# A change to a kernel

A Trainium2 kernel in raw Bass. Each change is traced through the code before it is run; then its result is given, and at the end why.

## The inputs

The reference program's inputs, by name, type and shape:

~~~text
L0_attn_x: float32 [8, 512, 256]
L0_attn_Wq: float32 [256, 1024]
L0_attn_Wkv: float32 [256, 512]
L0_attn_Wo: float32 [1024, 256]
L0_attn_bo: float32 [256]
L0_ffn_ln_gamma: float32 [256]
L0_ffn_ln_beta: float32 [256]
L0_ffn_fc1_q: int32 [256, 1024]
L0_ffn_fc1_scales: float32 [2, 1024]
L0_ffn_fc1_bias: float32 [1024]
L0_ffn_fc2_q: int32 [1024, 256]
L0_ffn_fc2_scales: float32 [8, 256]
L0_ffn_fc2_bias: float32 [256]
L1_attn_Wq: float32 [1024, 256]
L1_attn_Wk: float32 [256, 256]
L1_attn_Wv: float32 [256, 256]
L1_attn_Wo: float32 [256, 1024]
L1_ffn_q_w: float32 [256, 256]
L1_ffn_q_b: float32 [256]
L1_ffn_k_w: float32 [256, 128]
L1_ffn_k_b: float32 [128]
L1_ffn_v_w: float32 [256, 128]
L1_ffn_v_b: float32 [128]
L1_ffn_o_w: float32 [256, 256]
L1_ffn_o_b: float32 [256]
L1_ffn_router_w: float32 [256, 8]
L1_ffn_router_b: float32 [8]
L1_ffn_w1: float32 [8, 256, 512]
L1_ffn_b1: float32 [8, 512]
L1_ffn_w2: float32 [8, 512, 256]
L1_ffn_b2: float32 [8, 256]
~~~

## The kernel

This version passes the check below. Parts that the changes do not touch are left out, as marked.

~~~python
from contextlib import ExitStack
import numpy as np
import concourse.bass as bass
from concourse import mybir
F32 = mybir.dt.float32
F32R = mybir.dt.float32r
I32 = mybir.dt.int32
ACT = mybir.ActivationFunctionType
ALU = mybir.AluOpType
AX = mybir.AxisListType
P = 128
BATCH, SEQ, D = 8, 512, 256
TT = SEQ // P
KD = D // P
HEADS, KVH, HD = 16, 4, 64
GRP = HEADS // KVH
PAIRS = HEADS // 2
INNER = HEADS * HD
HALF = HD // 2
EPS = 1e-5
def gated_hold(nc_sem):
    def hold(eng, semaphore, value):
        eng.wait_ge(semaphore, value)
        eng.sem_inc(nc_sem, 1)
# ... lines 25 to 28 left out
        for sem, order in ((ahead_sem, ahead), (main_sem, main)):
# ... lines 30 to 34 left out
        for sem, count in self.starts:
            eng.sem_inc(sem, count)
    def sem(self, key):
        return self.where[key][0]
    def at(self, seq, *key):
        sem, pos, per = self.where[key]
        i, offset = seq
        return sem, i * per + (per * (offset + 1) + pos)
FIRST = (0, -1)
def shift(seq, n):
    return seq[0], seq[1] + n
# ... lines 46 to 65 left out
def turns(eng, run_steps, ahead, order, before_loop=None):
# ... lines 67 to 72 left out
def attention(nc, const, x_in, x_out, w_q, w_kv, w_o, out_bias, rope_tab, decay_tab, softmax, name):
    ctx = ExitStack()
    with ctx:
        sb = lambda n, s, dt=F32: ctx.enter_context(nc.sbuf_tensor(f"{name}_{n}", s, dt))
        sem = lambda n: ctx.enter_context(nc.semaphore(f"{name}_{n}"))
        ident = const["ident"]
        KVW = KVH * HD
        HH = HEADS // 2
# ... lines 81 to 87 left out
        xb = sb("xb", [P, TT, D])
# ... lines 89 to 100 left out
        if softmax:
            probs = sb("probs", [P, 2, TT, SEQ])
            rs = sb("rs", [P, HEADS, TT])
            ri = sb("ri", [P, TT, HEADS])
            mx = sb("mx", [P, HEADS, TT])
            rrep = sb("rrep", [P, SEQ])
        else:
            dec = sb("dec", [P, HEADS, SEQ])
        if softmax:
            ot = sb("ot", [P, SEQ])
        ath, atl = (sb(n, [P, PAIRS, SEQ], F32R) for n in ("ath", "atl"))
        r = sb("r", [P, 2, D])
        st6, mv, vare, rstd = sb("st6", [P, 2, 6]), sb("mv", [P, 2, 2]), sb("vare", [P, 2, 1]), sb("rstd", [P, 2, 1])
        ps_s = ctx.enter_context(nc.psum_tensor(f"{name}_ps_s", [P, 4, SEQ], F32))
        if softmax:
            ps_p = ctx.enter_context(nc.psum_tensor(f"{name}_ps_p", [P, 2, SEQ], F32))
        MISC = 2 if softmax else 4
        ps_m = ctx.enter_context(nc.psum_tensor(f"{name}_ps_m", [P, MISC, SEQ], F32))
# ... lines 119 to 129 left out
        stored = [sem(f"stored{s}") for s in range(2)]
        hold = gated_hold(const["held"])
        units = [("Q", 1, t) for t in range(TT)] + [("Q", 0, t) for t in range(TT)] + [("KV", t) for t in range(TT)]
        turned = lambda u: [("QT",) + u[1:] + (b,) for b in range(2)] if u[0] == "Q" else [("KT", u[1], b) for b in range(2)]
        pe_o, dve_o, act_o, pool_o = [], [], [], []
        def project(u):
            pe_o.append(u)
            dve_o.append(("ROT",) + u)
            if u[0] == "KV":
                dve_o.append(("VC", u[1]))
            pool_o.extend((n,) + u for n in (("Y0", "Y1", "HI", "LO") if not HI_ACT else ("Y0", "Y1", "LO")))
            if HI_ACT:
                act_o.append(("HI",) + u)
        def turn_over(u):
            pe_o.extend(turned(u))
            act_o.extend(("C",) + k for k in turned(u))
# ... lines 146 to 149 left out
        for unit, (at, back) in plan.items():
# ... lines 151 to 192 left out
        S = {}
        ahead = {}
# ... lines 195 to 197 left out
        pe_s, dve_s, act_s, pool_s = (S[n] for n in ("tensor", "vector", "scalar", "gpsimd"))
        misc = [k for k in pe_o if k[0] not in ("S", "P")]
        misc = [k[:2] if k[0] == "A" else k for k in misc if k[0] != "A" or k[2] == 0]
        bank = {k: n % MISC for n, k in enumerate(misc)}
# ... lines 202 to 208 left out
        own = lambda i, key: (i[0], i[1] + 1) if is_ahead(key) else i
# ... lines 210 to 228 left out
        with nc.Block() as block:
# ... lines 230 to 346 left out
            def _(dve):
                dve_s.start(dve)
                def split_weights(n):
                    raw, hi, lo = raw_and_parts()[n]
                    if n == 1 and softmax:
                        dve.wait_ge(weights_in[1], 16)
                        keys = raw.rearrange("p (k n) -> p k n", k=KD)[:, :, 0:KVW]
# ... lines 354 to 369 left out
                            op = vv.tensor_copy(xth[:, k, :], ps_m[:, bank["T", k], :])
# ... lines 371 to 373 left out
                            op = vv.tensor_tensor(xtl[:, k, :], ps_m[:, bank["T", k], :], xth[:, k, :].bitcast(F32), ALU.subtract)
# ... lines 375 to 397 left out
                            op = vv.tensor_copy(v[:, 0, t, :], ps_m[:, bank["KV", t], KVW:2 * KVW])
# ... lines 399 to 434 left out
                                op = vv.tensor_tensor(atl[:, p, :], ps_m[:, bank["A", p], :], ath[:, p, :].bitcast(F32), ALU.subtract)
# ... lines 436 to 438 left out
                            op = vv.tensor_tensor(ot[:, :], ps_m[:, bank["A", p], :], rrep[:, :], ALU.mult)
# ... lines 440 to 445 left out
                            op = vv.tensor_tensor(r[:, t % 2, :], ps_m[:, bank["W", t], 0:D], xb[:, t, :], ALU.add)
# ... lines 447 to 461 left out
            def _(act):
# ... lines 463 to 471 left out
                def steps(i, run):
                    for key in run:
                        kind, j = key[0], own(i, key)
                        if kind == "C":
# ... lines 476 to 479 left out
                            if k[0] == "QT":
                                half = k[1]
                                if t == 0 and b == 0:
                                    act.wait_ge(*pe_s.at(shift(j, -1), "S", HH * half + HH - 1, 3))
                                op = nc.scalar.copy(qs[:, HH * half + 4 * b:HH * half + 4 * b + 4, P * t:P * t + P], src)
                            else:
                                if t == 0 and b == 0:
                                    act.wait_ge(*pe_s.at(shift(j, -1), "S", HEADS - 1, 3))
# ... lines 488 to 490 left out
                        elif kind == "X":
                            h, t = key[1:]
                            act.wait_ge(*dve_s.at(j, "M", h, t))
                            if t == 0:
                                act.wait_ge(*(pe_s.at(j, "P", h - 2, TT - 1) if h >= 2 else pe_s.at(shift(j, -1), "P", h + HEADS - 2, TT - 1)))
                                act.wait_ge(*dve_s.at(shift(j, -1), "I", h))
                            op = nc.scalar.activation(probs[:, h % 2, t, :], ps_s[:, t, :], ACT.Exp, bias=mx[:, h, t:t + 1], scale=1.0,
                                                      accum_out=rs[:, h, t:t + 1])
                        elif kind == "E":
# ... lines 500 to 502 left out
                            act.wait_ge(*pe_s.at(shift(j, offset), "A", p, TT - 1))
                            op = nc.scalar.copy(weights_of(h, c), ps_p[:, c % 2, :])
                        elif kind == "RC":
                            p = key[1]
                            if softmax:
                                act.wait_ge(*pe_s.at(j, "R", p))
                                act.wait_ge(*(dve_s.at(j, "O", p - 1) if p else dve_s.at(shift(j, -1), "O", PAIRS - 1)))
                                op = nc.scalar.copy(rrep[:, :], ps_m[:, bank["R", p], :])
                            else:
                                act.wait_ge(*pe_s.at(j, "A", p, TT - 1))
                                act.wait_ge(*pe_s.at(shift(j, -1), "W", TT - 1))
# ... lines 514 to 517 left out
            def _(pool):
                pool_s.start(pool)
                def steps(i, run):
                    for key in run:
                        kind, j = key[0], own(i, key)
                        u = key[1:]
                        if kind in ("Y0", "Y1", "HI", "LO"):
                            heads, rows, stack = rows_of(u)
                            half = lambda n, c: rt[:, n, 0:heads * HD].rearrange("p (h c d) -> p h c d", c=2, d=HALF)[:, :, c, :]
# ... lines 527 to 556 left out
def softmax_attention(nc, const, x_in, x_out, inverse, w_q, w_kv, w_o, out_bias, rope_tab, name):
    ctx = ExitStack()
    with ctx:
        sb = lambda n, s, dt=F32: ctx.enter_context(nc.sbuf_tensor(f"{name}_{n}", s, dt))
        sem = lambda n: ctx.enter_context(nc.semaphore(f"{name}_{n}"))
        ident = const["ident"]
        KVW = KVH * HD
        HH = HEADS // 2
# ... lines 565 to 567 left out
        woh, wol = (sb(n, [P, PAIRS, D], F32R) for n in ("woh", "wol"))
        bias = sb("bias", [P, D])
        rope = sb("rope", [P, TT, 2, HD])
        xc, xb = sb("xc", [P, TT, D]), sb("xb", [P, TT, D])
        xth, xtl = (sb(n, [P, KD, SEQ], F32R) for n in ("xth", "xtl"))
        rt = sb("rt", [P, 2, HH * HD])
        st = sb("st", [P, 2, HH * 2 * HD])
        kst = sb("kst", [P, TT, KVH * 2 * HD])
        qs = sb("qs", [P, HEADS, SEQ], F32R)
        ks = sb("ks", [P, 2, KVH, SEQ], F32R)
        v = sb("v", [P, 2, TT, KVW])
        pt = sb("pt", [P, RING, TT, SEQ])
# ... lines 580 to 588 stand in the diff
        weights_in, hi_split, weights_split = [sem(f"weights_in{n}") for n in range(3)], sem("hi_split"), sem("weights_split")
# ... lines 590 to 603 stand in the diff
            assert 0 <= at < 2 * ROUND, (at, keys)
            if at < ROUND:
# ... lines 606 to 659 stand in the diff
            if eng != "sync":
                S[eng] = Steps(sem(f"{eng}_ahead"), sem(f"{eng}_main"), ahead[eng], [k for k in order[eng] if k not in ahead_keys[eng]])
        pe_s, dve_s, act_s, pool_s = (S[n] for n in ENGINES[:4])
        misc = [k[:2] if k[0] == "W" else k for k in order["tensor"] if k[0] not in ("S", "P", "A") and not (k[0] == "W" and k[2])]
        bank = {k: n % 2 for n, k in enumerate(misc)}
        emptied = {"T": lambda k: (dve_s, ("XL", k[1])), "KV": lambda k: (dve_s, ("VC", k[1])), "Q": lambda k: (dve_s, ("ROT",) + k),
                   "QT": lambda k: (act_s, ("C",) + k), "KT": lambda k: (act_s, ("C",) + k), "W": lambda k: (dve_s, ("F", k[1]))}
        units = [k for k in order["tensor"] if k[0] in ("Q", "KV")]
        st_place = {("HI",) + k: n % 2 for n, k in enumerate(u for u in units if u[0] == "Q")}
        rt_place = {("ROT",) + k: 0 for k in units}
# ... lines 670 to 672 left out
        def bank_before(j, n):
            for m in range(n - 1, -1, -1):
                if s_bank(m) == s_bank(n):
                    return (j, "X", m // 4, m % 4)
            m = max(m for m in range(ROUND) if s_bank(m) == s_bank(n))
            return (shift(j, -1), "X", m // 4, m % 4)
        nq, nkv, no = KD * INNER, KD * 2 * KVW, PAIRS * D
        pt_line = pt[:, :, :, :].rearrange("p r c n -> p (r c n)")
        late = probs[:, 1, :, :].rearrange("p t n -> p (t n)")
        raw_and_parts = ((pt_line[:, nkv:nkv + nq], wqh, wql), (pt_line[:, 0:nkv], wkh, wkl), (late[:, 0:no], woh, wol))
        flat = lambda x: x[:, :, :].rearrange("p k n -> p (k n)")
        def rows_of(u):
            heads = HH if u[0] == "Q" else KVH
            stack = st[:, st_place[("HI",) + u], :] if u[0] == "Q" else kst[:, u[1], :]
            return heads, rt[:, 0, 0:heads * HD].rearrange("p (h d) -> p h d", d=HD), stack.rearrange("p (h d) -> p h d", d=2 * HD)
# ... lines 688 to 695 stand in the diff
                def step(i, index, key):
                    kind = key[0]
                    if kind == "LX":
# ... lines 699 to 706 stand in the diff
                        for b in range(2):
# ... lines 708 to 734 stand in the diff
                        step((i, 0), i, key)
                for key in order["sync"]:
                    if key[0] != "LX":
                        step((BATCH - 2, 0), BATCH - 2, key)
# ... lines 739 to 746 stand in the diff
                pe_s.start(pe)
                def steps(i, run):
                    in_misc = [x for x in misc if x in run or x + (0,) in run]
                    for key in run:
                        kind, j = key[0], own(i, key)
                        product = key[:2] if kind == "W" else key
                        if product in bank:
                            m = ps_m[:, bank[product], :]
                        if product in bank and (kind != "W" or key[2] == 0):
# ... lines 756 to 764 left out
                        elif kind in ("Q", "KV"):
                            t = key[-1]
                            pe.wait_ge(weights_split, 2 if kind == "Q" else 1)
# ... lines 768 to 773 left out
                        elif kind == "QT":
                            half, t, b = key[1:]
                            u = ("Q", half, t)
                            pe.wait_ge(*pool_s.at(j, "LO", *u))
                            for a in range(4):
                                at = 2 * HD * (4 * b + a)
                                last = nc.tensor.transpose(m[:, P * a:P * a + P], st[:, st_place[("HI",) + u], at:at + 2 * HD], ident[:, :])
                        elif kind == "KT":
                            at = 2 * HD * key[1]
                            pe.wait_ge(*pool_s.at(j, "LO", "KV", TT - 1))
                            for t in range(TT):
                                last = nc.tensor.transpose(m[:, P * t:P * t + P], kst[:, t, at:at + 2 * HD], ident[:, :])
# ... lines 786 to 793 stand in the diff
                            pe.wait_ge(*act_s.at(*bank_before(j, n)))
                            for b in range(2):
                                last = nc.tensor.matmul(ps_s[:, s_bank(n), :], qs[:, h, P * t:P * t + P], ks[:, b, g, :], start=(b == 0), stop=(b == 1))
                        elif kind == "P":
                            h, c = key[1:]
                            if c == 0:
                                pe.wait_ge(*act_s.at(j, "X", h, 3))
                            ph, pc, seq = (h, c - 2, j) if c >= 2 else (h - 1, c + 2, j) if h else (HEADS - 1, c + 2, shift(j, -1))
                            pe.wait_ge(*(dve_s if pc % 2 == 0 else act_s).at(seq, "E", ph, pc))
                            for t in range(TT):
                                last = nc.tensor.transpose(ps_p[:, c % 2, P * t:P * t + P], probs[:, h % 2, t, P * c:P * c + P], ident[:, :])
                        elif kind == "A":
                            p, c = key[1:]
                            g = 2 * p // GRP
                            if c == 0:
                                pe.wait_ge(*pool_s.at(j, "VV", g // 3))
                                pe.wait_ge(*(dve_s.at(j, "O", p - 1) if p else dve_s.at(shift(j, -1), "O", PAIRS - 1)))
                            pe.wait_ge(*(act_s if c % 2 else dve_s).at(j, "E", 2 * p + 1, c))
# ... lines 812 to 814 left out
                        elif kind == "W":
# ... lines 816 to 818 left out
                            pe.wait_ge(*pool_s.at(j, "OL", PAIRS - 1 if part else PAIRS // 2 - 1))
# ... lines 820 to 825 left out
            def _(dve):
                own = owner("vector")
                dve_s.start(dve)
                vv = nc.vector
                def split_weights(n):
                    raw, hi, lo = raw_and_parts[n]
                    if n == 1:
                        dve.wait_ge(weights_in[1], 16)
                        keys = raw.rearrange("p (k n) -> p k n", k=KD)[:, :, 0:KVW]
                        vv.tensor_scalar(keys, keys, HD ** -0.5, None, ALU.mult).then_inc(keys_scaled, 1)
                    dve.wait_ge(hi_split, (2, 1, 3)[n])
                    vv.tensor_tensor(flat(lo), raw, flat(hi).bitcast(F32), ALU.subtract).then_inc(weights_split, 1)
                split_weights(1)
                def steps(i, run):
                    rot = [k for k in run if k[0] == "ROT"]
                    for key in run:
# ... lines 842 to 846 left out
                        if kind == "XH":
                            k = key[1]
                            dve.wait_ge(*pe_s.at(j, "T", k))
                            if k == 0:
                                dve.wait_ge(*pe_s.at(shift(j, -1), "Q", 1, TT - 1))
                            op = vv.tensor_copy(xth[:, k, :], ps_m[:, bank["T", k], :])
# ... lines 853 to 855 left out
                            op = vv.tensor_tensor(xtl[:, k, :], ps_m[:, bank["T", k], :], xth[:, k, :].bitcast(F32), ALU.subtract)
                        elif kind == "ROT":
# ... lines 858 to 861 left out
                            for seq, k in last_use(i, rot, key, rt_place, ahead["vector"], order["vector"]):
                                dve.wait_ge(*pool_s.at(seq, "LO", *k[1:]))
# ... lines 864 to 867 left out
                        elif kind == "VC":
                            t = key[1]
                            dve.wait_ge(*pe_s.at(j, "KV", t))
                            dve.wait_ge(*pool_s.at(shift(j, -1), "VV", 1))
                            op = vv.tensor_copy(v[:, 0, t, :], ps_m[:, bank["KV", t], KVW:2 * KVW])
                        elif kind == "M":
                            h, t = key[1:]
                            dve.wait_ge(*pe_s.at(j, "S", h, t))
                            if t == 0:
                                dve.wait_ge(*act_s.at(shift(j, -1), "X", h, TT - 1))
                            op = vv.tensor_reduce(out=mx[:, h, t:t + 1], in_=ps_s[:, s_bank(4 * h + t), :], axis=AX.X, op=ALU.max, negate=True)
                        elif kind == "I":
                            h = key[1]
                            dve.wait_ge(*act_s.at(j, "X", h, TT - 1))
                            op = vv.reciprocal(ri[:, h, :], rs[:, h, :])
                        elif kind == "E":
                            h, c = key[1:]
                            dve.wait_ge(*pe_s.at(j, "P", h, c))
                            offset, p = pairs_before(h)
                            dve.wait_ge(*pe_s.at(shift(j, offset), "A", p, c))
                            op = vv.tensor_copy(weights_of(h, c), ps_p[:, c % 2, :])
                        elif kind == "O":
# ... lines 890 to 908 stand in the diff
                            op = vv.bn_aggr(mv[:, t % 2, :], st6[:, t % 2, :])
# ... lines 910 to 916 stand in the diff
            def _(act):
                own = owner("scalar")
                act_s.start(act)
                def hi_weights(n):
                    act.wait_ge(weights_in[n], 16)
# ... lines 922 to 927 left out
                def steps(i, run):
                    for key in run:
                        kind, j = key[0], own(i, key)
                        if kind == "C":
                            k = key[1:]
                            act.wait_ge(*pe_s.at(j, *k))
                            if k[0] == "QT":
                                half, t, b = k[1:]
                                if t == 0 and b == 0:
                                    act.wait_ge(*pe_s.at(shift(j, -1), "S", HH * half + HH - 1, 3))
                                op = nc.scalar.copy(qs[:, HH * half + 4 * b:HH * half + 4 * b + 4, P * t:P * t + P], ps_m[:, bank[k], :].rearrange("p (a s) -> p a s", s=P))
                            else:
                                g = k[1]
                                act.wait_ge(*pe_s.at(shift(j, -1), "S", GRP * g + GRP - 1, 3))
                                op = nc.scalar.copy(ks[:, 0, g, :], ps_m[:, bank[k], :])
                        elif kind == "X":
                            h, t = key[1:]
                            act.wait_ge(*dve_s.at(j, "M", h, t))
                            if t == 0:
                                act.wait_ge(*(pe_s.at(j, "P", h - 2, TT - 1) if h >= 2 else pe_s.at(shift(j, -1), "P", h + HEADS - 2, TT - 1)))
                                act.wait_ge(*dve_s.at(shift(j, -1), "I", h))
                            op = nc.scalar.activation(probs[:, h % 2, t, :], ps_s[:, s_bank(4 * h + t), :], ACT.Exp, bias=mx[:, h, t:t + 1], scale=1.0,
                                                      accum_out=rs[:, h, t:t + 1])
                        elif kind == "E":
# ... lines 952 to 954 left out
                            act.wait_ge(*pe_s.at(shift(j, offset), "A", p, c))
# ... lines 956 to 959 left out
            def _(pool):
                own = owner("gpsimd")
                pool_s.start(pool)
                def steps(i, run):
                    hi = [k for k in run if k in st_place]
                    for key in run:
                        kind, j = key[0], own(i, key)
                        u = key[1:]
                        if kind in ("Y0", "Y1", "HI", "LO"):
                            heads, rows, stack = rows_of(u)
                            half = lambda n, c: rt[:, n, 0:heads * HD].rearrange("p (h c d) -> p h c d", c=2, d=HALF)[:, :, c, :]
# ... lines 971 to 985 left out
                        elif kind == "VV":
                            part = slice(0, 3 * HD) if key[1] == 0 else slice(3 * HD, KVW)
                            hold(pool, *pe_s.at(shift(j, -1), "A", PAIRS - 1 if key[1] else PAIRS - 3, TT - 1))
                            hold(pool, *dve_s.at(j, "VC", TT - 1))
                            op = nc.gpsimd.tensor_copy(v[:, 1, :, part], v[:, 0, :, part])
                        elif kind == "XB":
                            hold(pool, xb_loaded, 16 * j[0] + (16 * j[1] + 16))
                            hold(pool, bias_in, 16)
                            op = nc.gpsimd.tensor_tensor(xb[:, :, :], xb[:, :, :], bias[:, :].unsqueeze(1).broadcast_to([P, TT, D]), ALU.add)
                        elif kind == "OH":
                            p = key[1]
# ... lines 997 to 1007 stand in the diff
                            op = nc.gpsimd.tensor_scalar(vare[:, t % 2, :], mv[:, t % 2, 1:2], EPS, None, ALU.add)
                        elif kind == "RSTD":
                            t = key[1]
                            hold(pool, *pool_s.at(j, "EPS", t))
                            hold(pool, *(dve_s.at(j, "N", t - 2) if t >= 2 else dve_s.at(shift(j, -1), "N", t + 2)))
                            op = nc.gpsimd.tensor_tensor(rstd[:, t % 2, :], vare[:, t % 2, :], const["minus_half"][:, :], ALU.pow)
                        op.then_inc(pool_s.sem(key), 1)
                turns(pool, steps, ahead["gpsimd"], order["gpsimd"])
def quantized_ffn(nc, const, x_in, x_out, gamma_beta, q1, s1, b1, q2, s2, b2, name):
    F = q1.shape[1]
    FT = F // P
    ctx = ExitStack()
    with ctx:
        sb = lambda n, s, dt=F32: ctx.enter_context(nc.sbuf_tensor(f"{name}_{n}", s, dt))
        sem = lambda n: ctx.enter_context(nc.semaphore(f"{name}_{n}"))
# ... lines 1023 to 1031 left out
        xb = sb("xb", [P, TT, D])
# ... lines 1033 to 1038 left out
        st6, st6x = sb("st6", [P, 2, 6]), sb("st6x", [P, TT, 6])
        mv, mvx = sb("mv", [P, 2, 2]), sb("mvx", [P, TT, 2])
        vare, varex = sb("vare", [P, 2, 1]), sb("varex", [P, TT, 1])
        rstd, rstdx = sb("rstd", [P, 2, 1]), sb("rstdx", [P, TT, 1])
# ... lines 1043 to 1047 left out
        stored = [sem(f"stored{k}") for k in range(2)]
        hold = gated_hold(const["held"])
# ... lines 1050 to 1067 left out
        S, ahead = {}, {}
        for eng_name, o in (("tensor", pe_o), ("vector", dve_o), ("scalar", act_o), ("gpsimd", pool_o)):
            ahead[eng_name] = [k for k in o if is_ahead(k)]
            S[eng_name] = Steps(sem(f"{eng_name}_ahead"), sem(f"{eng_name}_main"), ahead[eng_name], [k for k in o if not is_ahead(k)])
        pe_s, dve_s, act_s, pool_s = (S[n] for n in ("tensor", "vector", "scalar", "gpsimd"))
        own = lambda i, key: (i[0], i[1] + 1) if is_ahead(key) else i
        BANKS = 7
        bank = {k: n % BANKS for n, k in enumerate(pe_o)}
        emptied = {"T": (dve_s, "HT"), "H": (act_s, "S"), "W": (dve_s, "F")}
        with nc.Block() as block:
            @block.sync
            def _(sp):
                for k in range(2):
                    sp.sem_inc(stored[k], 32)
                def load(i, index):
                    hold(sp, *dve_s.at(shift(i, -1), "XB"))
                    sp.dma_start(xc[:, :, :], x_in[bass.ds(index, 1), :, :].rearrange("o (t p) d -> p (o t) d", p=P)).then_inc(x_loaded, 16)
                def store(i, index):
                    for t in range(TT):
                        hold(sp, *dve_s.at(i, "N", t))
                        sp.dma_start(x_out[bass.ds(index, 1), P * t:P * t + P, :].rearrange("o p d -> p (o d)"), outt[:, t % 2, :]).then_inc(stored[t % 2], 16)
                sp.dma_start(qi1[:, :, :], q1.rearrange("(k p) n -> p k n", p=P)).then_inc(first_in, 16)
                sp.dma_start(sc1[:, :, :].rearrange("p k n -> p (k n)"), s1.rearrange("k n -> (k n)").partition_broadcast(P)).then_inc(first_in, 16)
# ... lines 1091 to 1093 left out
                sp.dma_start(b2r[:, :], b2.partition_broadcast(P)).then_inc(bias_in, 16)
                sp.dma_start(qi2[:, :, :], q2.rearrange("(k p) n -> p k n", p=P)).then_inc(second_in, 16)
                sp.dma_start(sc2[:, :, :].rearrange("p k n -> p (k n)"), s2.rearrange("k n -> (k n)").partition_broadcast(P)).then_inc(second_in, 16)
# ... lines 1097 to 1170 left out
                            op = nc.vector.tensor_scalar(ht[:, k, :], ps[:, bank["T", k], :], gb[:, 0, k:k + 1], gb[:, 1, k:k + 1], ALU.mult, ALU.add)
# ... lines 1172 to 1192 left out
                            op = nc.vector.scalar_tensor_tensor(out=r[:, t % 2, :], in0=ps[:, bank["W", t], 0:D], scalar=0.5, in1=xb[:, t, :], op0=ALU.mult, op1=ALU.add)
# ... lines 1194 to 1249 left out
MH, KPH, VAR = 16, 8, 4
MAX_ROW = VAR - 1
QUADS = MH // 4
# ... lines 1253 to 1256 left out
def latent_attention(nc, const, x_in, sorted_out, counts, pieces_in, w, name):
    ctx = ExitStack()
    with ctx:
        sb = lambda n, s, dt=F32: ctx.enter_context(nc.sbuf_tensor(f"{name}_{n}", s, dt))
        sem = lambda n: ctx.enter_context(nc.semaphore(f"{name}_{n}"))
# ... lines 1262 to 1283 left out
        ri = sb("ri", [P, TT, MH])
# ... lines 1285 to 1287 left out
        ot = sb("ot", [P, QUADS, SEQ])
# ... lines 1289 to 1295 left out
        lg, ex, pr, eq, key_, oh1, p2, oh2, oh, wt, at, at1, at2 = (small(n) for n in ("lg", "ex", "pr", "eq", "key", "oh1", "p2", "oh2", "oh", "wt", "at", "at1", "at2"))
        before = sb("before", [P, TT + 1, E_])
# ... lines 1298 to 1303 left out
        ps_s, ps_t, ps_a, ps_m = (ctx.enter_context(nc.psum_tensor(f"{name}_{n}", [P, banks, SEQ], F32))
# ... lines 1305 to 1310 left out
        hold = gated_hold(const["held"])
        ROT, LEAD, ROUND = 30, 20, 16 * QUADS
# ... lines 1313 to 1316 left out
        gaps, ahead_keys = {}, {"tensor": set(), "vector": set(), "scalar": set(), "gpsimd": set()}
        def put(gap, eng, *keys, ahead=False):
            if gap >= ROUND:
                assert ahead
                gap, ahead = gap - ROUND, False
            gaps.setdefault((gap, eng), []).extend(keys)
            if ahead:
                ahead_keys[eng].update(keys)
# ... lines 1325 to 1361 left out
        S, ahead, order = {}, {}, {}
# ... lines 1363 to 1366 left out
        pe_s, dve_s, act_s, pool_s = (S[n] for n in ("tensor", "vector", "scalar", "gpsimd"))
        misc = [k for k in order["tensor"] if k[0] not in ("S", "ST", "A")]
        bank = {k: n % 2 for n, k in enumerate(misc)}
# ... lines 1370 to 1379 left out
        with nc.Block() as block:
# ... lines 1381 to 1428 left out
            def _(pe):
                own = owner("tensor")
# ... lines 1431 to 1520 left out
            def _(dve):
                own = owner("vector")
# ... lines 1523 to 1558 left out
                    "OH": lambda: vv.tensor_tensor(A3(oh), A3(oh1), A3(oh2), ALU.add),
# ... lines 1560 to 1578 left out
                            op = vv.tensor_tensor(xtl[:, k, :], ps_m[:, bank["T", k], :], xth[:, k, :].bitcast(F32), ALU.subtract)
# ... lines 1580 to 1653 left out
            def _(act):
                own = owner("scalar")
# ... lines 1656 to 1706 left out
            def _(pool):
                own = owner("gpsimd")
# ... lines 1709 to 1767 left out
def sparse_experts(nc, const, x_in, by_expert, answers, bias_parts, counts, raw, staged, w, x_out, name):
    w1, w2 = w["w1"], w["w2"]
    F = w1.shape[2]
    FT = F // P
    U = 8
    ctx = ExitStack()
    with ctx:
        sb = lambda n, s, dt=F32: ctx.enter_context(nc.sbuf_tensor(f"{name}_{n}", s, dt))
        sem = lambda n: ctx.enter_context(nc.semaphore(f"{name}_{n}"))
# ... lines 1777 to 1799 left out
        st6, mv, vare, rstd, shift_by = sb("st6", [P, 2, TT, 6]), sb("mv", [P, 2, TT, 2]), sb("vare", [P, 2, TT, 1]), sb("rstd", [P, 2, TT, 1]), sb("shift_by", [P, 2, TT, 1])
# ... lines 1801 to 1805 left out
        turned, xh_done, xl_done, h_done, g_done, back, gh_done, gl_done, y_done, yo_done = (
            sem(n) for n in ("turned", "xh_done", "xl_done", "h_done", "g_done", "back", "gh_done", "gl_done", "y_done", "yo_done"))
        added, summed, stats, means, eps_done, rstd_done, normed = (
            sem("added"), sem("summed"), sem("stats"), sem("means"), sem("eps_done"), sem("rstd_done"), sem("normed"))
        stored, h_biased = sem("stored"), sem("h_biased")
        hold = gated_hold(const["held"])
# ... lines 1812 to 1834 left out
        turn = lambda i, n: i + n // U
        with nc.Block() as block:
# ... lines 1837 to 1942 left out
            def _(dve):
# ... lines 1944 to 1981 left out
                def one_slot(i, s):
# ... lines 1983 to 1998 left out
                    if inside(i, n):
# ... lines 2000 to 2002 left out
                        if not isinstance(i, int) or U * i + n >= 4:
                            dve.wait_ge(answered[(n - 4) % U], 16 * turn(i, n - 4) + 16)
                        vv.tensor_scalar(yo[:, n % 4, :], ps_y[:, n % 2, 0:D], xt[:, n % U, D + 1:D + 2], None, ALU.mult).then_inc(yo_done, 1)
                slots(dve, one_slot)
                for b in range(BATCH):
# ... lines 2008 to 2010 left out
                    vv.scalar_tensor_tensor(out=y_part(b, 1), in0=x_part(b), scalar=2.0, in1=y_part(b, 0), op0=ALU.mult, op1=ALU.add).then_inc(summed, 1)
                    dve.wait_ge(summed, b + 1)
                    for t in range(TT):
                        vv.bn_stats(st6[:, b % 2, t, :], y_part(b, 1)[:, D * t:D * t + D]).then_inc(stats, 1)
                    if b >= 2:
                        dve.wait_ge(normed, TT * (b - 1))
                    for t in range(TT):
                        hold(dve, stats, TT * b + t + 1)
                        vv.bn_aggr(mv[:, b % 2, t, :], st6[:, b % 2, t, :]).then_inc(means, 1)
            @block.scalar
            def _(act):
# ... lines 2022 to 2025 left out
                def one_slot(i, s):
                    n = s + 2
                    if inside(i, n):
                        act.wait_ge(turned, count(i, n) + 1)
# ... lines 2030 to 2037 left out
                    if inside(i, n):
                        act.wait_ge(back, count(i, n) + 1)
# ... lines 2040 to 2043 left out
                for b in range(BATCH):
                    act.wait_ge(rstd_done, b + 1)
                    for t in range(TT):
                        nc.scalar.activation(y_part(b, 0)[:, D * t:D * t + D], y_part(b, 1)[:, D * t:D * t + D], ACT.Identity,
                                             bias=shift_by[:, b % 2, t, :], scale=rstd[:, b % 2, t, :]).then_inc(normed, 1)
                    act.wait_ge(normed, TT * (b + 1))
                    nc.scalar.dma_start(x_out[b].rearrange("(t p) d -> p t d", p=P), y_part(b, 0).rearrange("p (t d) -> p t d", d=D)).then_inc(stored, 16)
            @block.gpsimd
            def _(pool):
# ... lines 2053 to 2055 left out
                for e in range(E_):
                    nc.gpsimd.indirect_dma_start(by_expert[:, :], bass.IndirectOffsetOnAxis(ap=tail_i[:, e:e + 1], axis=0), blank[:, e, :].bitcast(F32), None).then_inc(tails_in, 16)
                def one_slot(i, s):
                    n = s - 1
                    if inside(i, n):
                        hold(pool, yo_done, count(i, n) + 1)
                        nc.gpsimd.indirect_dma_start(answers[:, :], bass.IndirectOffsetOnAxis(ap=xt[:, n % U, D:D + 1].bitcast(I32), axis=0), yo[:, n % 4, :], None).then_inc(answered[n % U], 16)
# ... lines 2063 to 2067 left out
                for b in range(BATCH):
# ... lines 2069 to 2071 left out
                    nc.gpsimd.tensor_scalar(vare[:, b % 2, :, :], mv[:, b % 2, :, 1:2], EPS, None, ALU.add).then_inc(eps_done, 1)
                    hold(pool, eps_done, 3 * b + 1)
                    nc.gpsimd.tensor_tensor(rstd[:, b % 2, :, :], vare[:, b % 2, :, :], const["minus_half"][:, :].unsqueeze(1).broadcast_to([P, TT, 1]), ALU.pow).then_inc(eps_done, 1)
                    hold(pool, eps_done, 3 * b + 2)
                    nc.gpsimd.tensor_tensor(shift_by[:, b % 2, :, :], mv[:, b % 2, :, 0:1], rstd[:, b % 2, :, :], ALU.mult).then_inc(eps_done, 1)
                    hold(pool, eps_done, 3 * b + 3)
                    nc.gpsimd.tensor_scalar(shift_by[:, b % 2, :, :], shift_by[:, b % 2, :, :], -1.0, None, ALU.mult).then_inc(rstd_done, 1)
# ... lines 2079 to 2093 left out
def build(nc, a, out):
    ctx = ExitStack()
    with ctx:
        const = constants(nc, ctx)
        x1, x2, x3 = (nc.dram_tensor(n, [BATCH, SEQ, D], F32, kind="Internal").ap() for n in ("x1", "x2", "x3"))
        mla = {k[7:]: v for k, v in a.items() if k.startswith("L1_ffn_")}
# ... lines 2100 to 2106 stand in the diff
        bias_parts = nc.dram_tensor("bias_parts", [2, E_, D], F32, kind="Internal").ap()
        raw = ctx.enter_context(nc.sbuf_tensor("raw", [P, RAW, KD * 2 * D], F32))
        staged = [ctx.enter_context(nc.semaphore(f"staged{k}")) for k in range(RAW)]
        first = [(*piece_load(mla, raw, *PIECES[c]), staged[c]) for c in range(RAW)]
        latent_attention(nc, const, x3, by_expert, counts, first, mla, "mla")
        sparse_experts(nc, const, x3, by_expert, answers, bias_parts, counts, raw, staged, mla, out, "moe")
def tables():
    f = np.float32
    inv = (f(1.0) / np.power(f(10000.0), np.arange(0, HD, 2, dtype=f) / f(HD))).astype(f)
    ang = (np.arange(SEQ, dtype=f)[:, None] * inv[None, :]).astype(f).T
# ... lines 2117 to 2165 left out
~~~

## The check

Each version is built for the chip and then run in the instruction-level simulator with its race detector on. The run must end, and the outputs must be finite and agree with the reference within bounds. A version can fail by a data race, a semaphore race, a deadlock, NaN or inf, wrong values, a read of memory that it has not written, or a refusal by the build. The simulator fills memory that was never written with NaN and refuses most reads of bytes that still belong to an earlier tile.

## Change 1, to the kernel above

~~~diff
--- before.py
+++ after.py
@@ -580,9 +580,8 @@
         probs = sb("probs", [P, 2, TT, SEQ])
         rs, ri, mx = (sb(n, [P, HEADS, TT]) for n in ("rs", "ri", "mx"))
         rrep = sb("rrep", [P, SEQ])
-        ot = sb("ot", [P, SEQ])
+        ot = sb("ot", [P, 2, SEQ])
         ath, atl = (sb(n, [P, PAIRS, SEQ], F32R) for n in ("ath", "atl"))
-        r = sb("r", [P, 2, D])
         st6, mv, vare, rstd = sb("st6", [P, 2, 6]), sb("mv", [P, 2, 2]), sb("vare", [P, 2, 1]), sb("rstd", [P, 2, 1])
         ps_s, ps_p, ps_a, ps_m = (ctx.enter_context(nc.psum_tensor(f"{name}_{n}", [P, banks, SEQ], F32))
                                   for n, banks in (("ps_s", S_BANKS), ("ps_p", 2), ("ps_a", 1), ("ps_m", 2)))
@@ -590,14 +589,14 @@
         rope_in, bias_in, keys_scaled = sem("rope_in"), sem("bias_in"), sem("keys_scaled")
         x_loaded, xb_loaded = sem("x_loaded"), sem("xb_loaded")
         inverse_out, inverse_in, swapped = sem("inverse_out"), sem("inverse_in"), [sem(f"swapped{g}") for g in range(KVH)]
-        stored = [sem(f"stored{s}") for s in range(2)]
+        stored = sem("stored")
         hold = gated_hold(const["held"])
         weights_of = lambda h, c: pt[:, h % RING, c, :]
         def pairs_before(h):
             if h >= RING:
                 return 0, (h - RING) // 2
             return -1, max(x for x in range(HEADS) if x % RING == h % RING) // 2
-        ROUND, S0 = 4 * HEADS, 36
+        ROUND, S0 = 4 * HEADS, 32
         ENGINES = ("tensor", "vector", "scalar", "gpsimd", "sync")
         gaps, ahead_keys = {}, {eng: set() for eng in ENGINES}
         def put(at, eng, *keys):
@@ -606,54 +605,45 @@
                 ahead_keys[eng].update(keys)
             gaps.setdefault((at % ROUND, eng), []).extend(keys)
         turned = lambda u: [("QT",) + u[1:] + (b,) for b in range(2)]
-        attend = lambda p, c: S0 + 8 * p + (10, 12, 14, 15)[c]
-        for g in range(ROUND):
-            h, c = g // 4, g % 4
-            put(S0 + g + 5, "tensor", ("P", h, c))
-            put(S0 + g + 5, "scalar" if c % 2 else "vector", ("E", h, c))
-        for g in range(ROUND):
-            h, c = g // 4, g % 4
-            put(S0 + g, "tensor", ("S", h, c)); put(S0 + g, "vector", ("M", h, c))
-            if c == 3:
-                put(S0 + g + 2, "vector", ("I", h))
+        for h in range(HEADS):
+            for c in range(TT):
+                at = S0 + 4 * h + c // 2 * 2
+                put(at + 6, "tensor", ("P", h, c)); put(at + 6, "scalar" if c % 2 else "vector", ("E", h, c))
+                put(at, "tensor", ("S", h, c)); put(at + 1, "vector", ("M", h, c)); put(at + 1, "scalar", ("X", h, c))
+            put(S0 + 4 * h + 6, "vector", ("I", h))
+            put(S0 + 4 * h + 7, "sync", ("RW", h)); put(S0 + 4 * h + 11, "sync", ("RR", h))
         for p in range(PAIRS):
+            at = S0 + 8 * p
             for c in range(TT):
-                put(attend(p, c), "tensor", ("A", p, c))
-            at = attend(p, TT - 1) + 1
-            put(at, "vector", ("O", p)); put(at, "gpsimd", ("OH", p), ("OL", p))
-            put(S0 + 8 * p + 10, "sync", ("RW", p), ("RR", p))
-        def project(at, u):
-            put(at, "tensor", u)
-            put(at + 1, "vector", ("ROT",) + u, *([("VC", u[1])] if u[0] == "KV" else []))
-            put(at + 1, "gpsimd", *((n,) + u for n in ("Y0", "Y1", "HI", "LO")))
-        def turn_over(at, key):
-            put(at, "tensor", key); put(at, "scalar", ("C",) + key)
+                put(at + 12 + c // 2 * 2, "tensor", ("A", p, c))
+            put(at + 18, "vector", ("O", p)); put(at + (28, 22, 18)[min(p, 2)], "gpsimd", ("OH", p), ("OL", p))
+        def project(d, u):
+            put(2 * d, "tensor", u)
+            put(2 * d + 2, "vector", ("ROT",) + u, *([("VC", u[1])] if u[0] == "KV" else []))
+            put(2 * d + 2, "gpsimd", *((n,) + u for n in ("Y0", "Y1", "HI", "LO")))
+        def turn_over(d, *keys):
+            for key in keys:
+                put(2 * d, "tensor", key); put(2 * d, "scalar", ("C",) + key)
         for k in range(KD):
             put(0, "tensor", ("T", k)); put(0, "vector", ("XH", k), ("XL", k))
-        for t, at in enumerate((2, 5, 8, 11)):
-            project(at, ("KV", t))
-        for t, (at, back) in enumerate(((14, 18), (17, 22), (21, 26), (25, 29))):
-            project(at, ("Q", 0, t))
-            for b in range(2):
-                turn_over(back + b, ("QT", 0, t, b))
-        for g, at in enumerate((16, 20, 28, 40)):
-            turn_over(at, ("KT", g)); put(at + 1, "sync", ("KD", g))
-        for t, (at, back) in enumerate(((33, (37, 38)), (39, (43, 44)), (45, (52, 57)), (47, (58, 59)))):
-            project(at, ("Q", 1, t))
-            for b in range(2):
-                turn_over(back[b], ("QT", 1, t, b))
-        put(31, "gpsimd", ("VV", 0)); put(46, "gpsimd", ("VV", 1))
-        put(63, "gpsimd", ("XB",)); put(63, "sync", ("LB",))
-        for t, at in enumerate((48, 50, 53, 55)):
-            at += ROUND
-            put(at, "tensor", ("W", t, 0)); put(at + 1, "tensor", ("W", t, 1))
+        for t, d in enumerate((1, 2, 4, 5)):
+            project(d, ("KV", t))
+        for g, d in enumerate((8, 10, 12, 17)):
+            turn_over(d, ("KT", g)); put(2 * d + 1, "sync", ("KD", g))
+        for (half, t), (d, back) in {(0, 0): (6, 9), (0, 1): (8, 11), (0, 2): (9, 13), (0, 3): (12, 15), (1, 0): (13, 16), (1, 1): (16, 19), (1, 2): (17, 20), (1, 3): (21, 24)}.items():
+            project(d, ("Q", half, t))
+            turn_over(back, *turned(("Q", half, t)))
+        put(24, "gpsimd", ("VV", 0)); put(40, "gpsimd", ("VV", 1))
+        put(ROUND + 2, "sync", ("LB",), ("LX",)); put(ROUND + 8, "gpsimd", ("XB",))
+        for t, d in enumerate((24, 25, 28, 29)):
+            at = ROUND + 2 * d
+            put(at, "tensor", ("W", t, 0), ("W", t, 1))
             put(at + 2, "vector", ("F", t), ("B", t), ("G", t)); put(at + 2, "gpsimd", ("EPS", t), ("RSTD", t))
             put(at + 4, "vector", ("N", t)); put(at + 4, "sync", ("ST", t))
-        put(ROUND + 2, "sync", ("LX",))
-        for g in range(ROUND):
-            h, c = g // 4, g % 4
-            put(S0 + g, "scalar", ("X", h, c))
         S, ahead, order = {}, {}, {}
+        turn = {"P": 0, "T": 1, "QT": 1, "KT": 1, "A": 2, "S": 3, "Q": 4, "KV": 4, "W": 4}
+        for d in range(0, ROUND, 2):
+            gaps[d, "tensor"] = sorted(gaps.get((d, "tensor"), []) + gaps.pop((d + 1, "tensor"), []), key=lambda k: turn[k[0]])
         for eng in ENGINES:
             order[eng] = [k for g in range(ROUND) for k in gaps.get((g, eng), [])]
             ahead[eng] = [k for k in order[eng] if k in ahead_keys[eng]]
@@ -688,8 +678,7 @@
         with nc.Block() as block:
             @block.sync
             def _(sp):
-                for s in range(2):
-                    sp.sem_inc(stored[s], 32)
+                sp.sem_inc(stored, 16 * TT)
                 (raw_q, _, _), (raw_kv, _, _), (raw_o, _, _) = raw_and_parts
                 own = owner("sync")
                 batch = lambda ap, index: ap[bass.ds(index, 1), :, :].rearrange("o (t p) d -> p (o t) d", p=P)
@@ -699,8 +688,8 @@
                         hold(sp, *pe_s.at(shift(i, 1), "T", KD - 1))
                         sp.dma_start(xc[:, :, :], batch(x_in, index + 2)).then_inc(x_loaded, 16)
                     elif kind == "LB":
-                        hold(sp, *dve_s.at(i, "F", TT - 1))
-                        sp.dma_start(xb[:, :, :], batch(x_in, index + 1)).then_inc(xb_loaded, 16)
+                        hold(sp, stored, 16 * TT * i[0] + (16 * TT * i[1] + 16 * TT))
+                        sp.dma_start(xb[:, :, :], batch(x_in, index)).then_inc(xb_loaded, 16)
                     elif kind == "KD":
                         g = key[1]
                         hold(sp, *act_s.at(own(i, key), "C", "KT", g))
@@ -708,27 +697,26 @@
                             to, at = slice(HD * b, HD * b + HD), slice(HD - HD * b, 2 * HD - HD * b)
                             sp.dma_start(ks[to, 1, g, :].bitcast(F32), ks[at, 0, g, :].bitcast(F32)).then_inc(swapped[g], 16)
                     elif kind == "RW":
-                        j, p = own(i, key), key[1]
-                        hold(sp, *dve_s.at(j, "I", 2 * p + 1))
-                        hold(sp, *(dve_s.at(j, "O", p - 1) if p else dve_s.at(shift(j, -1), "O", PAIRS - 1)))
-                        sp.dma_start(inverse.rearrange("s (t p) -> p s t", p=P), ri[:, 2 * p:2 * p + 2, :], allow_slow_non_contiguous=True).then_inc(inverse_out, 16)
+                        j, h = own(i, key), key[1]
+                        hold(sp, *dve_s.at(j, "I", h))
+                        hold(sp, *(dve_s.at(j, "O", h // 2 - 2) if h >= 4 else dve_s.at(shift(j, -1), "O", PAIRS + h // 2 - 2)))
+                        sp.dma_start(inverse[h % 4].rearrange("(t p) -> p t", p=P), ri[:, h, :], allow_slow_non_contiguous=True).then_inc(inverse_out, 16)
                     elif kind == "RR":
-                        j, p = own(i, key), key[1]
-                        hold(sp, inverse_out, 128 * j[0] + (128 * j[1] + 16 * p + 16))
-                        for s in range(2):
-                            sp.dma_start(rrep[HD * s:HD * s + HD, :], inverse[s].partition_broadcast(HD)).then_inc(inverse_in, 16)
+                        j, h = own(i, key), key[1]
+                        hold(sp, inverse_out, 256 * j[0] + (256 * j[1] + 16 * h + 16))
+                        hold(sp, *(dve_s.at(j, "O", h // 2 - 1) if h >= 2 else dve_s.at(shift(j, -1), "O", PAIRS - 1)))
+                        sp.dma_start(rrep[HD * (h % 2):HD * (h % 2) + HD, :], inverse[h % 4].partition_broadcast(HD)).then_inc(inverse_in, 16)
                     elif kind == "ST":
                         t = key[1]
                         hold(sp, *dve_s.at(i, "N", t))
-                        sp.dma_start(x_out[bass.ds(index, 1), P * t:P * t + P, :].rearrange("o p d -> p (o d)"), r[:, t % 2, :]).then_inc(stored[t % 2], 16)
+                        sp.dma_start(x_out[bass.ds(index, 1), P * t:P * t + P, :].rearrange("o p d -> p (o d)"), xb[:, t, :]).then_inc(stored, 16)
                 sp.dma_start(xc[:, :, :], batch(x_in, 0)).then_inc(x_loaded, 16)
                 sp.dma_start(raw_kv.rearrange("p (k n) -> p k n", k=KD), w_kv.rearrange("(k p) n -> p k n", p=P)).then_inc(weights_in[1], 16)
                 sp.dma_start(raw_q.rearrange("p (k n) -> p k n", k=KD), w_q.rearrange("(k p) n -> p k n", p=P)).then_inc(weights_in[0], 16)
                 sp.dma_start(rope[:, :, :, :], rope_tab).then_inc(rope_in, 16)
                 sp.dma_start(raw_o.rearrange("p (k n) -> p k n", k=PAIRS), w_o.rearrange("(k p) n -> p k n", p=P)).then_inc(weights_in[2], 16)
                 sp.dma_start(bias[:, :], out_bias.partition_broadcast(P)).then_inc(bias_in, 16)
-                sp.dma_start(xb[:, :, :], batch(x_in, 0)).then_inc(xb_loaded, 16)
-                for key in [("LX",)] + [k for k in ahead["sync"] if k[0] != "LB"]:
+                for key in [("LX",)] + ahead["sync"]:
                     step(FIRST, -1, key)
                 with sp.Fori(0, BATCH - 2) as i:
                     for key in order["sync"]:
@@ -739,8 +727,7 @@
                 for key in order["sync"]:
                     if key not in ahead_keys["sync"] and key[0] != "LX":
                         step((BATCH - 1, 0), BATCH - 1, key)
-                for s in range(2):
-                    hold(sp, stored[s], 32 * BATCH + 32)
+                hold(sp, stored, 16 * TT * (BATCH + 1))
             @block.tensor
             def _(pe):
                 own = owner("tensor")
@@ -786,8 +773,8 @@
                         elif kind == "S":
                             h, t = key[1:]
                             g, n = h // GRP, 4 * h + t
-                            if h % HH == 0 and t == 0:
-                                pe.wait_ge(*act_s.at(j, "C", "QT", h // HH, TT - 1, 1))
+                            if h % GRP == 0:
+                                pe.wait_ge(*act_s.at(j, "C", "QT", h // HH, t, g % 2))
                             if h % GRP == 0 and t == 0:
                                 pe.wait_ge(*act_s.at(j, "C", "KT", g))
                                 pe.wait_ge(swapped[g], 32 * j[0] + (32 * j[1] + 32))
@@ -890,19 +877,18 @@
                             p = key[1]
                             dve.wait_ge(*pe_s.at(j, "A", p, TT - 1))
                             dve.wait_ge(inverse_in, 256 * j[0] + (256 * j[1] + 32 * p + 32))
-                            dve.wait_ge(*(pool_s.at(j, "OL", p - 1) if p else pool_s.at(shift(j, -1), "OL", PAIRS - 1)))
-                            op = vv.tensor_tensor(ot[:, :], ps_a[:, 0, :], rrep[:, :], ALU.mult)
+                            dve.wait_ge(*(pool_s.at(j, "OL", p - 2) if p >= 2 else pool_s.at(shift(j, -1), "OL", PAIRS + p - 2)))
+                            op = vv.tensor_tensor(ot[:, p % 2, :], ps_a[:, 0, :], rrep[:, :], ALU.mult)
                         elif kind == "F":
                             t = key[1]
                             dve.wait_ge(*pe_s.at(j, "W", t, 1))
                             if t == 0:
                                 dve.wait_ge(*pool_s.at(j, "XB"))
-                            dve.wait_ge(stored[t % 2], 32 * j[0] + (32 * j[1] + 16 * (t // 2) + 32))
-                            op = vv.tensor_tensor(r[:, t % 2, :], ps_m[:, bank["W", t], 0:D], xb[:, t, :], ALU.add)
+                            op = vv.tensor_tensor(xb[:, t, :], ps_m[:, bank["W", t], 0:D], xb[:, t, :], ALU.add)
                         elif kind == "B":
                             t = key[1]
                             dve.wait_ge(*dve_s.at(j, "F", t))
-                            op = vv.bn_stats(st6[:, t % 2, :], r[:, t % 2, :])
+                            op = vv.bn_stats(st6[:, t % 2, :], xb[:, t, :])
                         elif kind == "G":
                             t = key[1]
                             hold(dve, *dve_s.at(j, "B", t))
@@ -910,7 +896,7 @@
                         elif kind == "N":
                             t = key[1]
                             dve.wait_ge(*pool_s.at(j, "RSTD", t))
-                            op = vv.tensor_scalar(r[:, t % 2, :], r[:, t % 2, :], mv[:, t % 2, 0:1], rstd[:, t % 2, :], ALU.subtract, ALU.mult)
+                            op = vv.tensor_scalar(xb[:, t, :], xb[:, t, :], mv[:, t % 2, 0:1], rstd[:, t % 2, :], ALU.subtract, ALU.mult)
                         op.then_inc(dve_s.sem(key), 1)
                 turns(dve, steps, ahead["vector"], order["vector"])
             @block.scalar
@@ -997,11 +983,11 @@
                             hold(pool, *dve_s.at(j, "O", p))
                             if p == 0:
                                 hold(pool, *pe_s.at(shift(j, -1), "W", TT - 1, 1))
-                            op = nc.gpsimd.tensor_copy(ath[:, p, :], ot[:, :])
+                            op = nc.gpsimd.tensor_copy(ath[:, p, :], ot[:, p % 2, :])
                         elif kind == "OL":
                             p = key[1]
                             hold(pool, *pool_s.at(j, "OH", p))
-                            op = nc.gpsimd.tensor_tensor(atl[:, p, :], ot[:, :], ath[:, p, :].bitcast(F32), ALU.subtract)
+                            op = nc.gpsimd.tensor_tensor(atl[:, p, :], ot[:, p % 2, :], ath[:, p, :].bitcast(F32), ALU.subtract)
                         elif kind == "EPS":
                             t = key[1]
                             hold(pool, *dve_s.at(j, "G", t))
@@ -2100,7 +2086,7 @@
         by_expert = nc.dram_tensor("by_expert", [E_ * ROOM + E_ * P, ROW], F32, kind="Internal").ap()
         answers = nc.dram_tensor("answers", [2 * BATCH * SEQ + 2 * E_ * P, D], F32, kind="Internal").ap()
         counts = ctx.enter_context(nc.sbuf_tensor("counts", [P, E_], F32))
-        inverse = nc.dram_tensor("inverse", [2, SEQ], F32, kind="Internal").ap()
+        inverse = nc.dram_tensor("inverse", [4, SEQ], F32, kind="Internal").ap()
         softmax_attention(nc, const, a["L0_attn_x"], x1, inverse, a["L0_attn_Wq"], a["L0_attn_Wkv"], a["L0_attn_Wo"], a["L0_attn_bo"], a["rope0"], "soft")
         quantized_ffn(nc, const, x1, x2, a["gamma_beta"], a["L0_ffn_fc1_q"], a["L0_ffn_fc1_scales"], a["L0_ffn_fc1_bias"], a["L0_ffn_fc2_q"], a["L0_ffn_fc2_scales"], a["L0_ffn_fc2_bias"], "ffn")
         attention(nc, const, x2, x3, a["L1_attn_Wq"], a["L1_attn_Wkv"], a["L1_attn_Wo"], None, a["rope1"], a["decay"], False, "decay")
~~~

### Trace

1. Hunks in order.
   - Allocation: `ot` becomes `[P, 2, SEQ]` and `r` is removed.
   - `stored` becomes one semaphore. `S0` goes from 36 to 32.
   - The schedule is rewritten: P/E/S/M/X/I, `RW`/`RR` per head, O/OH/OL, projections, turn-overs, VV, LB/LX/XB, W/F/N/ST. The tensor gaps are merged in pairs and sorted.
   - Sync: the start count of `stored`, LB, RW, RR and ST (now from `xb`), the removed first `xb` load, and the final hold.
   - PE: S waits on `("C","QT",...)` for each t.
   - Vector: O uses `ot[:, p % 2]`; F, B and N work in place on `xb`, and the `stored` wait in F is gone.
   - Pool: OH and OL read `ot[:, p % 2]`.
   - `inverse` grows to `[4, SEQ]`.

2. Space and operands. `ot` gains 2 KiB per partition and `r` frees 2 KiB, a net of zero. F reads one PSUM operand and one SBUF operand, so it stays within the rule of one PSUM input for VectorE. N works in place on fp32. All of this is legal.

3. Ahead and main. Keys put at `at < ROUND` are ahead keys (batch i+1). Keys at 64 and above are main keys (batch i), placed in gap `at % 64`. Within a gap the order is put order, by `.extend(keys)`; only tensor gaps are re-sorted.

4. Is `xb` overwritten too early? LB at 66 is main in gap 2 and waits for `stored` ≥ 64i+64. At i=0 the initial 64 meets it; at i=1 the value 128 needs all four stores of batch 0. A store follows N, which follows RSTD, EPS, G, B and F. No store of batch i can be issued before LB, because F(0) waits for XB, which holds on `xb_loaded` ≥ 16i+16. At i=7 the main keys still include LB, for index 7. The final hold of 64·9 = 576 equals 64 + 8·64. This place closes.

5. Is `mv`/`st6` reuse ordered? FBG fall at 50, 52, 58 and 60; N at 52, 54, 60 and 62. In gap 52 N(0) was put before F(1), and G(2) comes at 58 after N(0). N(0) waited for RSTD(0), which held EPS(0), so the read of `mv` by the pool is also past.

6. `ot` with two slots. O(p) waits for `OL` of p-2, or for p=0 and 1 the previous batch's OL(6) and OL(7). OL(0) is at 60 and O(2) at 66; OL(1) is at 62 and O(3) at 74. No wait points backward. OH(0) at 60 holds W(3,1) of the previous batch, which PE issues at 58 and which needs nothing later from the pool than OL(7) in gap 42. No cycle here.

7. The S wait per t. Heads 0-3 use half 0, b=0; heads 4-7 use b=1; `h // HH, t, g % 2` names exactly those copies. QT(0,3) is at 30 and S(0) at 32; QT(1,3) is at 48 and S(8) at 64. KT(3) is in gap 34; its copy waits for S(15,3) of the previous batch, in gap 30. KD(3) follows at 35, ahead of S(12) at 80. This closes too.

8. VV and A. VV(0) in gap 24 holds A(5,3), at 86, which is gap 22. VV(1) in gap 40 holds A(7,3), at 102, which is gap 38. Both are satisfiable.

9. `inverse_in`. O(p) waits for 256j+32p+32, the full sum of RR(0) to RR(2p+1). RR(2p+2) holds O(p) first, so no later increment can stand in. The two halves of `rrep` are also protected by this hold.

10. `inverse_out`. RW(h) is at 39+4h and RR(h) at 43+4h. In the middle, gap 43 has RR(0) put in the loop's trip h=0, then RW(1) in trip h=1. The queue runs RW(0), RR(0), RW(1), RR(1), and each RR waits for the full 16h+16 before the next RW starts. No mixing happens in this stretch.

11. The wrap from head 15 to head 0 of the next batch. RW(15) is at 99, gap 35, main. RR(15) is at 103, gap 39, main. RW(0) is at 39, gap 39, ahead. RW(0) was put in the loop's first trip and RR(15) in its last, so gap 39 reads RW(0) of batch i+1, then RR(15) of batch i. This is the reverse of step 10.

12. Does anything make RW(15) complete before RW(0) of the next batch is issued? RW(0) holds `dve_s.at(j, "I", h)` for I(0) of i+1, and for h<4 `dve_s.at(shift(j, -1), "O", PAIRS + h // 2 - 2)`, which is O(6) of batch i. O(6) depends on RR(12) and RR(13), hence on RW(13) at most. I(0) depends on X(0,3) of the new batch. RR(14), ahead of RW(15) in gap 35, waits only for RW(14). KD(3) concerns other buffers. Nothing waits for RW(15).

13. Numbers for i=0. After RW(14), `inverse_out` is 240. RW(15) will add 16, and RW(0) of batch 1 adds 16 as well. RR(15) then waits for 256·0+240+16 = 256. Eight increments from each DMA reach 256 while part of RW(15) has not landed. The Trainium skill's page on DMA bandwidth and descriptors states that completion is not FIFO per issuing engine, and that two DMAs in flight on one semaphore can pass a wait early.

14. The consequence is that RR(15) may read `inverse[3]` before RW(15) has written all of it, so an unordered DRAM access follows from the same spot. It recurs for i = 0 to 6, wherever ahead keys are run. The former code put `("RW", p), ("RR", p)` adjacent, so no RW stood between a pair.

15. Could this instead be a deadlock? I(0) is in vector gap 38 and O(7) in gap 42, so RW(0) does not need RR(15). RR(0) in gap 43 holds O(7), which needs RR(15) in gap 39, earlier on the queue. It proceeds.

16. Weighing. The `xb`, `ot` and S changes close, and no cycle was found in the printed lines. The one fault is the wait of RR(15) on `inverse_out`, which two unordered DMAs can meet. The mixed wait comes before the read of `inverse[3]` that it should protect, so a semaphore race is the expected first report and the DRAM data race its companion. A pass remains possible only if the detector counts DMAs of one queue as ordered.

Verdict before the run: it fails with a semaphore race (chance of passing: 14 in 100).

### Result

The version failed with a semaphore race.

~~~text
SemaphoreRace: SP (I-374) waits for semaphore $112 soft_inverse_out >= 256, which can be met by SP (I-357) (incremented it to 256) and also by SP (I-370) (incremented it to 272): on hardware the wait may pass after either.
~~~

## Trying a fix

Steps 11 to 13 found this fault: the wait of I-374 for `soft_inverse_out` >= 256 is RR(15) of batch 0; I-357, which reaches 256, is RW(15), and I-370, which reaches 272, is RW(0) of batch 1. RR(15) must precede that RW(0) on the queue.

~~~diff
--- before.py
+++ after.py
@@ -612,5 +612,5 @@
                 put(at, "tensor", ("S", h, c)); put(at + 1, "vector", ("M", h, c)); put(at + 1, "scalar", ("X", h, c))
             put(S0 + 4 * h + 6, "vector", ("I", h))
-            put(S0 + 4 * h + 7, "sync", ("RW", h)); put(S0 + 4 * h + 11, "sync", ("RR", h))
+            put(S0 + 4 * h + 8, "sync", ("RW", h)); put(S0 + 4 * h + 11, "sync", ("RR", h))
         for p in range(PAIRS):
             at = S0 + 8 * p
~~~

RW(0) moves to gap 40, behind RR(15) in gap 39, so every RW is issued only after the wait of the preceding RR. RR(15) needs nothing of the new batch, so no cycle arises. RW(6) moves from gap 63 to gap 0 and becomes a main key, but keeps its place between RR(5) and `LB`. The remaining risk is a second fault in the rewritten schedule, perhaps in left-out lines, which the first report hid. Chance of passing: 80 in 100.

The patched version passed the check.

The run confirms the cause: with RR(15) in front of RW(0), the check reports no race, deadlock or wrong value. The patched version was not run on a chip. The patch cures the fault by order on the sync queue. It gives up having RW(0) of the next batch in flight before RR(15)'s wait passes. "Must precede" was too strict: a hold of RW(0) on the full count of RW(15), or a separate semaphore for it, would also make the wait safe. "RR(15) needs nothing of the new batch" holds for its own waits only. On the queue RR(15) stands behind KD(3) of the new batch, and the patch moves RW(15) behind KD(3) too; KD(3) waits for the copy of KT(3), which in the printed lines needs nothing of RW(15). That an ahead key belongs to batch i+1 rests on the left-out `owner`.

## Why change 1 failed

The Trainium skill's page on DMA decides the case: with two DMAs in flight on one semaphore, an intermediate count does not show which bytes landed. An increment that a wait does not count is safe once it is ordered after the wait, or after the increments that the wait counts. Before the change, each RR's hold on `inverse_out` gave the first order, across the batch boundary too. A chip could read `inverse[3]` stale (not run).

The trace in hindsight. Steps 11 to 13 decided it: the fold into gap 39, the missing order, and 240+16+16.

Step 12 has one false phrase: RR(14) "waits only for RW(14)". For h=14 it also holds `dve_s.at(j, "O", h // 2 - 1)`, that is O(6). The conclusion stands, since O(6) does not need RW(15).

Step 6 also goes too far in saying that W(3,1) needs nothing later from the pool than OL(7). W(3) takes the bank of W(1), which `emptied` ties to F(1) (the wait itself is in left-out lines). F(1) stands behind N(0) on the vector queue, and N(0) waits for RSTD(0) in pool gap 50. Gap 50 still comes before OH(0) in gap 60, so step 6 is right that there is no cycle.

Step 16's detector proviso was a guess; the result settles that this wait is reported. Steps 3 to 15 lean on `owner` too where they put an ahead key in batch i+1. Step 14's DRAM access was not reported; the patched version does not have it, because its RR(15) waits before RW(0) is issued. The doubts closed in steps 4 to 9 fit the pass of the patched version.

To carry over. When a rotated schedule splits a DMA write and the read that waits on its shared semaphore into separate gaps, fold the last pair modulo the round and check that no next-batch write that raises this semaphore is issued between them, unless it is ordered after the increments of the last write. In this kernel the append order decides within a sync gap.
